# A change to a kernel

A Trainium2 kernel in Tile for eight cores. Each change is traced through the code before it is run; then its result is given, and at the end why.

## The inputs

From the reference program:

~~~python
kernel_name = 'mk_macaron_d2_jaxref_r8_201f1c'
~~~

The reference program's inputs, by name, type and shape, before any split over the cores:

~~~text
L0_attn_hidden_states: bfloat16 [4, 512, 256]
L0_attn_Wq: bfloat16 [256, 1024]
L0_attn_Wk: bfloat16 [256, 1024]
L0_attn_Wv: bfloat16 [256, 256]
L0_attn_Wg: bfloat16 [256, 256]
L0_attn_Wgk0: bfloat16 [256, 16]
L0_attn_Wgk1: bfloat16 [16, 1024]
L0_attn_bgk1: bfloat16 [1024]
L0_attn_g_norm_w: bfloat16 [32]
L0_attn_Wo: bfloat16 [256, 256]
L0_ffn_gate_weight: bfloat16 [64, 256]
L0_ffn_Wg: bfloat16 [64, 176, 256]
L0_ffn_Wu: bfloat16 [64, 176, 256]
L0_ffn_Wd: bfloat16 [64, 256, 176]
L0_ffn_Sg: bfloat16 [352, 256]
L0_ffn_Su: bfloat16 [352, 256]
L0_ffn_Sd: bfloat16 [256, 352]
L1_attn_W_q: bfloat16 [256, 2048]
L1_attn_W_kv_down: bfloat16 [256, 64]
L1_attn_W_kv_up: bfloat16 [64, 2048]
L1_attn_W_o: bfloat16 [2048, 256]
L1_ffn_Wr: bfloat16 [256, 8]
L1_ffn_We: bfloat16 [8, 256, 256]
L1_ffn_be: bfloat16 [8, 256]
~~~

## The kernel

This version passes the check below. Parts that the changes do not touch are left out, as marked.

~~~python
import concourse.bass as bass
from concourse import mybir
BF = mybir.dt.bfloat16
F32 = mybir.dt.float32
I32 = mybir.dt.int32
F16 = mybir.dt.float16
FR = mybir.dt.float32r
AF = mybir.ActivationFunctionType
ALU = mybir.AluOpType
AX = mybir.AxisListType
G8 = [list(range(8))]
A8 = ("core_a", "core_b", "hbm")
STAGE = 99
def input_shard_spec():
    return {
        "L0_attn_hidden_states": (("core_a", "core_b"), "hbm", None),
        "L0_ffn_Wg": (A8, None, None),
        "L0_ffn_Wu": (A8, None, None),
        "L0_ffn_Wd": (A8, None, None),
        "L1_attn_W_q": (None, A8),
        "L1_attn_W_kv_up": (None, A8),
        "L1_attn_W_o": (A8, None),
    }
class K:
    def __init__(self, tc, ins, outs, wp, sp, pp, dp):
        self.tc, self.nc, self.ins, self.outs = tc, tc.nc, ins, outs
        self.wp, self.sp, self.pp, self.dp = wp, sp, pp, dp
        self.pid = tc.nc.partition_id()
    def ps(self, shape, dt=F32, tag="ps", bufs=None):
        kw = {} if bufs is None else {"bufs": bufs}
        return self.pp.tile(shape, dt, tag=tag, name=tag, **kw)
    def w(self, shape, dt, name):
        return self.wp.tile(shape, dt, name=name, tag=name)
    def t(self, shape, dt, name, bufs=None, tag=None):
        kw = {} if bufs is None else {"bufs": bufs}
        return self.sp.tile(shape, dt, name=name, tag=tag or name, **kw)
    def consts0(self):
        nc = self.nc
        g = nc.gpsimd
        self.identf = self.w([128, 128], F32, "identf")
        g.memset(self.identf[:], 1.0)
        g.affine_select(out=self.identf[:], in_=self.identf[:], pattern=[[-1, 128]], compare_op=ALU.is_equal,
                        fill=0.0, base=0, channel_multiplier=1)
        self.eps = self.w([128, 1], F32, "eps")
        g.memset(self.eps[:], 1e-5)
        self.mhalf = self.w([128, 16], F32, "mhalf")
        g.memset(self.mhalf[:], -0.5)
        self.ident = self.w([128, 128], BF, "ident")
        nc.scalar.copy(self.ident[:], self.identf[:])
    def consts(self):
        nc = self.nc
        g = nc.gpsimd
        def tri(name, pattern_step, cm, base, dt=BF):
            t = self.w([128, 128], dt, name)
            g.memset(t[:], 1.0)
            g.affine_select(out=t[:], in_=t[:], pattern=[[pattern_step, 128]], compare_op=ALU.is_ge, fill=0.0,
                            base=base, channel_multiplier=cm)
            return t
        self.Uin = tri("Uin", 1, -1, 0)
# ... lines 60 to 71 left out
        self.Sio = self.w([128, 96], F32, "Sio")
        g.iota(self.Sio[:], pattern=[[1, 96]], base=0, channel_multiplier=0, allow_small_or_imprecise_dtypes=True)
        self.pio = self.w([128, 1], F32, "pio")
        g.iota(self.pio[:], pattern=[[0, 1]], base=0, channel_multiplier=1, allow_small_or_imprecise_dtypes=True)
        self.is95 = self.w([128, 1], F32, "is95")
        g.tensor_scalar(self.is95[:], self.pio[:], 95.0, None, op0=ALU.is_equal)
        self.tokb = self.w([128, 1], F32, "tokb")
        ti = self.w([128, 8], F32, "ti")
        g.iota(ti[:], pattern=[[-2048, 8]], base=0, channel_multiplier=128, allow_small_or_imprecise_dtypes=True)
        g.tensor_tensor(ti[:], ti[:], self.blk[:], op=ALU.mult)
        for h in (4, 2):
            g.tensor_tensor(ti[:, 0:h], ti[:, 0:h], ti[:, h:2 * h], op=ALU.add)
        g.tensor_tensor(self.tokb[:], ti[:, 0:1], ti[:, 1:2], op=ALU.add)
    def consts2(self):
        nc = self.nc
        g = nc.gpsimd
        self.ident16 = self.w([128, 128], F16, "ident16")
        g.tensor_copy(self.ident16[:], self.identf[:])
        self.onesf = self.w([128, 256], F32, "onesf")
        g.memset(self.onesf[:], 1.0)
# ... lines 92 to 97 left out
        self.ebase = self.w([128, 64], F32, "ebase")
        g.iota(self.ebase[:], pattern=[[96, 64]], base=0, channel_multiplier=0, allow_small_or_imprecise_dtypes=True)
        f15 = self.w([128, 15], F32, "f15")
        g.memset(f15[:], 0.0)
        g.memset(f15[:, 0:7], 1.0)
        self.before = self.w([128, 8], F32, "before")
# ... lines 104 to 115 left out
        self.UG = self.w([128, 128], FR, "UG")
        g.tensor_scalar(self.UG[:], ug[:], mid[:], None, op0=ALU.subtract)
        self.zero = self.w([128, 128], FR, "zero")
        g.tensor_scalar(self.zero[:], ug[:], 0.0, None, op0=ALU.mult)
        self.midb = self.w([128, 2], FR, "midb")
        g.tensor_copy(self.midb[:], mid[:].broadcast_to([128, 2]))
# ... lines 122 to 144 left out
    def gate_sync(self, src):
        self.ngate = getattr(self, "ngate", 0) + 1
        d = self.dp.tile([1, src.shape[-1]], src.dtype, name="gate%d" % self.ngate, tag="gate%d" % self.ngate)
        return self.nc.sync.dma_start(out=d[:], in_=src).ins
    def loads1(self):
        nc, I = self.nc, self.ins
        q = nc.sync
        q.dma_start(out=self.sgu[:, 0], in_=I["L0_ffn_Sg"][:].rearrange("(m p) h -> p m h", p=88))
        q.dma_start(out=self.sgu[:, 1], in_=I["L0_ffn_Su"][:].rearrange("(m p) h -> p m h", p=88))
        q.dma_start(out=self.sd, in_=I["L0_ffn_Sd"][:].rearrange("(p j) m -> p j m", j=2))
    def loads_fold(self):
        nc, I = self.nc, self.ins
        self.mWq = self.ldw("L1_attn_W_q", 256)
        self.mWup = self.w([64, 256], BF, "mWup")
        nc.sync.dma_start(out=self.mWup[:], in_=I["L1_attn_W_kv_up"][:])
        self.mWo = self.ldw("L1_attn_W_o", 256)
    def ldw(self, name, n, dt=BF):
        t = self.w([128, 2, n], dt, "w_" + name)
        (self.nc.sync if dt == BF else self.nc.gpsimd).dma_start(
            out=t[:], in_=self.ins[name][:].rearrange("(j p) n -> p j n", p=128))
        return t
    def loads_gla(self, *after):
# ... lines 167 to 172 left out
        V, A = nc.vector.tensor_copy, nc.scalar.copy
        jobs, o = [], 0
        for key, n in (("Wgk0", 16), ("Wgk1", 1024), ("Wv", 256), ("Wg", 256), ("Wo", 256)):
            src = I["L0_attn_" + key]
            if key == "Wgk1":
# ... lines 178 to 181 left out
                o += n
            else:
                t = self.w([128, 2, n], FR, "w_L0_attn_" + key)
                sv = stb[:, o:o + 2 * n].rearrange("p (j n) -> p j n", j=2)
# ... lines 186 to 198 left out
    def late_loads(self):
        with self.tc.issue_after(self.gate_sync(self.x[0:1, 1])):
            self.loads_l1()
    def loads_l1(self):
# ... lines 203 to 208 left out
        q.dma_start(out=self.be[:], in_=I["L1_ffn_be"][:])
        self.We = self.w([128, 8, 2, 256], BF, "We")
        q.dma_start(out=self.We[:], in_=I["L1_ffn_We"][:].rearrange("e (j p) f -> p e j f", p=128))
        g = nc.gpsimd.tensor_copy(self.w([1, 8], F32, "lg_")[:], self.x[0:1, 1, 0:8])
        with self.tc.issue_after(g.ins):
            self.mWkd = ld("L1_attn_W_kv_down", 64, FR)
    def prep_gate(self):
        nc = self.nc
        p = self.ps([128, 2, 64], BF)
        for j in range(2):
            nc.tensor.transpose(p[:, j], self.gw[:, j * 128:(j + 1) * 128], self.ident[:64, :64])
        self.gwT = self.w([128, 2, 64], F32, "gwT")
        nc.scalar.copy(self.gwT[:], p[:])
    def prep_gu(self):
        nc = self.nc
        self.wguT = self.w([128, 8, 2, 2, 2, 88], BF, "wguT")
        for e in range(8):
            p = self.ps([128, 2, 2, 2, 88], BF)
            for gi, src in ((0, self.wg), (1, self.wu)):
                for j in range(2):
                    for mt in range(2):
                        nc.tensor.transpose(p[:, gi, j, mt], src[:, e, mt, j * 128:(j + 1) * 128],
                                            self.ident[:88, :88])
            nc.scalar.copy(self.wguT[:, e], p[:])
    def prep_d(self, es):
        nc = self.nc
        if es[0] == 0:
            self.wdT = self.w([88, 8, 2, 256], BF, "wdT")
        for e in es:
            p2 = self.ps([88, 2, 2, 128], BF)
            for mt in range(2):
                for j in range(2):
                    nc.tensor.transpose(p2[:, mt, j], self.wd[:, e, j, mt * 88:(mt + 1) * 88], self.ident[:])
            nc.scalar.copy(self.wdT[:, e].rearrange("p m (h j) -> p m j h", j=2), p2[:])
    def prep_shared(self):
        nc = self.nc
        self.sguT = self.w([128, 2, 2, 4, 88], BF, "sguT")
        for gi in range(2):
            p = self.ps([128, 2, 4, 88], BF)
            for j in range(2):
                for mt in range(4):
                    nc.tensor.transpose(p[:, j, mt], self.sgu[:, gi, mt, j * 128:(j + 1) * 128], self.ident[:88, :88])
            nc.scalar.copy(self.sguT[:, gi], p[:])
        self.sdT = self.w([88, 4, 256], BF, "sdT")
        p = self.ps([88, 4, 2, 128], BF)
        for mt in range(4):
            for j in range(2):
                nc.tensor.transpose(p[:, mt, j], self.sd[:, j, mt * 88:(mt + 1) * 88], self.ident[:])
        nc.scalar.copy(self.sdT[:].rearrange("p m (h j) -> p m j h", j=2), p[:])
    def prep_mha(self, *after):
# ... lines 259 to 261 left out
        for h in range(2):
            for j in range(2):
                nc.tensor.transpose(p[:, h, j], self.mWq[:, j, h * 128:(h + 1) * 128], self.ident[:])
        nc.any.tensor_copy(WqT[:].rearrange("p h d -> p (h d)"), p[:].rearrange("p h j d -> p (h j d)"))
        WuT = self.w([128, 2, 64], BF, "WuT")
        p = self.ps([128, 2, 64], BF)
        for h in range(2):
            nc.tensor.transpose(p[:, h], self.mWup[:, h * 128:(h + 1) * 128], self.ident[:64, :64])
        nc.any.tensor_copy(WuT[:], p[:])
        fold = self.w([128, 256], FR, "fold")
        fold2 = self.w([128, 256], F16, "fold2")
        p = self.ps([128, 2, 2, 64])
        for j in range(2):
            for h in range(2):
                nc.tensor.matmul(p[:, j, h], lhsT=WqT[:, h, j * 128:(j + 1) * 128], rhs=WuT[:, h], start=True, stop=True)
        nc.any.tensor_copy(fold[:], p[:].rearrange("p j h l -> p (j h l)"))
        p = self.ps([128, 256])
        for h in range(2):
            nc.tensor.matmul(p[h * 64:(h + 1) * 64, :], lhsT=WuT[:, h], rhs=self.mWo[:, h], start=True, stop=True)
        nc.any.tensor_copy(fold2[:], p[:])
        self.myfold, self.myfold2 = fold, fold2
    def share_folds(self):
        self.fold = self.w([128, 8, 256], FR, "foldall")
        self.allgather(self.fold, self.myfold, "f1")
        self.fold2 = self.w([128, 8, 256], F16, "foldall2")
        self.allgather(self.fold2, self.myfold2, "f2")
    def allgather(self, every, mine, stream):
        tc = self.tc
        with tc.collective(replica_groups=G8, shared_outs=[every[:]], sems=1, stream=stream) as cc:
            (s,) = cc.sems
            cc.remote_dma_broadcast_einops(every[:], mine[:], remote_sem=s, repeat="R p f -> S p R f")
            cc.wait_inc(s, 16, acquire=[every[:]])
    def mm(self, out, pairs):
        for i, (l, r) in enumerate(pairs):
            ins = self.nc.tensor.matmul(out, lhsT=l, rhs=r, start=(i == 0), stop=(i == len(pairs) - 1))
        return ins
    def rpow(self, out, var, eps, n):
        ve = self.t([128, n], F32, "ve%d" % n, bufs=2)
        self.nc.vector.tensor_scalar(ve[:], var, eps, None, op0=ALU.add)
        self.nc.gpsimd.tensor_tensor(out, ve[:], self.mhalf[:, :n], op=ALU.pow)
    def ract(self, out, var, eps, n, scale=1.0):
        S = self.nc.scalar
        ve = self.t([128, n], F32, "va%d" % n, bufs=2)
        S.activation(ve[:], var, AF.Ln, bias=self.eps[:], scale=scale)
        S.activation(out, ve[:], AF.Exp, scale=-0.5)
    def layernorm(self, dt, src=None, act=True):
        nc, x = self.nc, self.x if src is None else src
        st = self.t([128, 2, 6], F32, "bnst")
        mv = self.t([128, 2, 2], F32, "bnmv")
        rs = self.t([128, 2], F32, "rstd")
        xn = self.t([128, 2, 256], dt, "xnf")
        for n in range(2):
            nc.vector.bn_stats(st[:, n], x[:, n])
            nc.vector.bn_aggr(mv[:, n], st[:, n])
            (self.ract if act else self.rpow)(rs[:, n:n + 1], mv[:, n, 1:2], 1e-5, 1)
            nc.vector.tensor_scalar(xn[:, n], x[:, n], mv[:, n, 0:1], rs[:, n:n + 1], op0=ALU.subtract, op1=ALU.mult)
        return xn
    def transpose_f32(self, xn, dt=BF):
        nc = self.nc
        p = self.ps([128, 2, 256])
        for n in range(2):
            for j in range(2):
                nc.tensor.transpose(p[:, j, n * 128:(n + 1) * 128], xn[:, n, j * 128:(j + 1) * 128], self.identf[:])
        xT32 = self.t([128, 2, 256], F32, "xT32")
        nc.scalar.copy(xT32[:], p[:])
        xT = self.t([128, 2, 256], dt, "xT")
        nc.vector.tensor_copy(xT[:], p[:])
        return xT32, xT
    def transpose_fr(self, xn, name="xTr"):
        nc = self.nc
        xT = self.t([128, 2, 256], FR, name, tag="xT32")
        for n in range(2):
            p = self.ps([128, 2, 128])
            for j in range(2):
                nc.tensor.transpose(p[:, j], xn[:, n, j * 128:(j + 1) * 128], self.identf[:])
            (nc.vector.tensor_copy if n == 0 else nc.scalar.copy)(xT[:, :, n * 128:(n + 1) * 128], p[:])
        return xT
    def table(self, name, after):
        with self.tc.issue_after(after.ins):
            self.nc.scalar.preload_act_table_set(name)
    def moe(self, layer):
        nc, tc, x = self.nc, self.tc, self.x
        V, S, P = nc.vector, nc.scalar, nc.gpsimd
        hp = layer == 0
        DT = F32 if hp else F16
        HT = BF if hp else F16
        xn = self.layernorm(F32, self.xb if hp else None, act=not hp)
        if hp:
            xnb = xn
        else:
            xnb = self.t([128, 2, 256], F16, "xnb")
            S.copy(xnb[:], xn[:])
# ... lines 354 to 365 left out
        for n in range(2):
            pT = self.ps([128, 2, 128])
            for j in range(2):
                nc.tensor.transpose(pT[:, j], xn[:, n, j * 128:(j + 1) * 128], self.identf[:])
            (V.tensor_copy if n == 0 else S.copy)(xT32[:, :, n * 128:(n + 1) * 128], pT[:])
        for n in range(2):
            for j in range(2):
# ... lines 373 to 384 left out
        for n in range(2):
            V.tensor_scalar(mask[:, n], tmp[:, n], v8[:, n, 5:6], None, op0=ALU.is_ge)
        mall = self.t([128, 8, 128], BF, "mall%d" % layer, tag="mall" if layer else "on")
        with tc.collective(replica_groups=G8, shared_outs=[mall[:]], sems=1, stream="m%d" % layer) as cc:
            (sm_,) = cc.sems
            cc.remote_dma_broadcast_einops(mall[:], mask[:].rearrange("p n e -> p (n e)"), remote_sem=sm_,
# ... lines 391 to 393 left out
        with tc.issue_after(mp.ins):
            dx = self.dp.tile([2048, 256], DT, name="dx%d" % layer, tag="dx%d" % layer)
            with tc.collective(replica_groups=G8, shared_outs=[dx[:]], sems=1, stream="x%d" % layer) as ccx:
                (smx,) = ccx.sems
                ccx.remote_dma_broadcast_einops(dx[:].rearrange("(r n p) d -> p r n d", r=8, p=128), xnb[:],
                                                remote_sem=smx, repeat="R p n d -> S p R n d")
                ccx.wait_inc(smx, 16, acquire=[dx[:]])
        nmx = self.t([128, 2], F32, "nmx")
        V.tensor_scalar(nmx[:], v8[:, :, 0], -1.0, None, op0=ALU.mult)
        ex = self.t([128, 2, 72], F32, "ex")
        sm = self.t([128, 2], F32, "sm")
# ... lines 405 to 418 left out
        M = self.t([128, 8, 16], BF, "M")
        V.tensor_copy(M[:], mall[:].rearrange("p r (n e) -> p (r n) e", n=2)[:, :, bass.ds(self.pid * 8, 8)]
                      .rearrange("p i e -> p e i"))
        pc = self.ps([128, 128])
        nc.tensor.matmul(pc[:], lhsT=M[:].rearrange("p e i -> p (e i)"), rhs=self.Uin[:], start=True, stop=True)
        R = self.t([128, 131], BF, "R")
        V.tensor_copy(R[:, 0:128], pc[:])
# ... lines 426 to 447 left out
        for g0, ne in ((0, 2), (2, 3), (5, 3)):
# ... lines 449 to 461 left out
            for k in range(ne):
                cmp = self.t([96, 128], BF, "cmp", bufs=2)
                V.tensor_scalar(cmp[:], pg[:, k, 0:128], r[:, k:k + 1], 0.0, op0=ALU.is_le, op1=ALU.add,
                                accum_out=jj[:, k:k + 1])
            lastv = V.tensor_tensor(idx[:, g0:g0 + ne], gx[:, :ne, 2], jj[:, :ne], op=ALU.add)
            for e in range(g0, g0 + ne):
                lastg = P.indirect_dma_start(buf[:, e], None, dx[:], bass.IndirectOffsetOnAxis(ap=idx[:, e:e + 1], axis=0))
        if hp:
            self.prep_d([0, 1, 2, 3])
        do = self.dp.tile([6144, 256], DT, name="do%d" % layer, tag="do%d" % layer)
        dov = do[:].rearrange("(r e s) h -> s r e h", r=8, s=96)
        ob = self.t([96, 8, 256], DT, "ob", tag="T4")
        idm = self.identf if hp else self.ident16
        bTs, aTs = {}, {}
        def ex_t(e):
            pt = self.ps([128, 2, 96], DT)
            for j in range(2):
                nc.tensor.transpose(pt[:, j], buf[:, e, j * 128:(j + 1) * 128], idm[:96, :96])
            bT = self.t([128, 2, 96], HT, "bT", bufs=3)
            bTs[e] = [bT]
            if hp:
                (V.tensor_copy if e < 2 else S.copy)(bT[:], pt[:])
                bTl = self.t([128, 2, 96], BF, "bTl", bufs=3)
                V.tensor_tensor(bTl[:], pt[:], bT[:], op=ALU.subtract)
                bTs[e].append(bTl)
            else:
                V.tensor_copy(bT[:], pt[:])
        def ex_gu(e):
            p = self.ps([88, 2, 2, 96])
            for gi in range(2):
                for mt in range(2):
                    self.mm(p[:, gi, mt], [(self.wguT[:, e, gi, j, mt], bp[:, j]) for j in range(2) for bp in bTs[e]])
            sg = self.t([88, 2, 96], F32, "sg", bufs=2)
            S.activation(sg[:], p[:, 0], AF.Silu)
            a = self.t([88, 2, 96], HT, "a", bufs=3)
            aTs[e] = [a]
            if hp:
                a32 = self.t([88, 2, 96], F32, "a32", bufs=2)
                V.tensor_tensor(a32[:], sg[:], p[:, 1], op=ALU.mult)
                S.copy(a[:], a32[:])
                al = self.t([88, 2, 96], BF, "al", bufs=3)
                V.tensor_tensor(al[:], a32[:], a[:], op=ALU.subtract)
                aTs[e].append(al)
            else:
                V.tensor_tensor(a[:], sg[:], p[:, 1], op=ALU.mult)
        with tc.collective(replica_groups=G8, shared_outs=[do[:]], sems=1, stream="o%d" % layer) as cc:
            (sm_,) = cc.sems
            def ex_d(e):
                p = self.ps([96, 256])
                lp = self.mm(p[:], [(ap[:, mt], self.wdT[:, e, mt]) for mt in range(2) for ap in aTs[e]])
                ls = S.copy(ob[:, e], p[:])
                if e in (0, 2, 4, 6, 7):
                    f = e - 1 if e in (2, 4, 6) else e
                    cc.remote_dma_broadcast_einops(dov[:, :, f:e + 1], ob[:, f:e + 1], remote_sem=sm_,
                                                   repeat="R s e h -> S s R e h", exact_deps=True)
                return lp, ls
            with tc.manual_schedule(engines={mybir.EngineType.PE}):
                for i in range(8 + 2):
                    if i < 8:
                        ex_t(i)
                    if hp and 2 <= i < 6:
                        self.prep_d([i + 2])
                    if 1 <= i < 9:
# ... lines 525 to 527 left out
            with tc.issue_after(lastv.ins):
# ... lines 529 to 535 left out
                for r in range(8):
                    for n in range(2):
                        nc.tensor.matmul(pp_[:], lhsT=self.ones[:], rhs=mw[:, r, n * 64:(n + 1) * 64].unsqueeze(1).broadcast_to([128, 2, 64]),
                                         start=(r == 0 and n == 0), stop=False)
                nc.tensor.matmul(pp_[:, 1], lhsT=self.ones[:], rhs=mask[:, 0], start=False, stop=False, skip_group_check=True)
                nc.tensor.matmul(pp_[:], lhsT=self.Ust[:], rhs=mask[:], start=False, stop=True)
                sl = self.t([128, 2, 64], F32, "sl")
                V.scalar_tensor_tensor(sl[:], pp_[:], 95.0, self.ebase[:].unsqueeze(1).broadcast_to([128, 2, 64]), op0=ALU.min, op1=ALU.add)
# ... lines 544 to 552 left out
            with tc.issue_after(lastp.ins), tc.issue_after(lasts.ins):
# ... lines 554 to 558 left out
                if hp:
                    V.tensor_tensor(xTl[:], xT32[:], xT[:], op=ALU.subtract)
                xparts = [xT, xTl] if hp else [xT]
                aS = self.t([88, 4, 256], HT, "aS", tag="gate")
                aSl = self.t([88, 4, 256], BF, "aSl", tag="v")
                for mt in range(4):
                    p = self.ps([88, 2, 256])
                    for gi in range(2):
                        self.mm(p[:, gi], [(self.sguT[:, gi, j, mt], xp[:, j]) for j in range(2) for xp in xparts])
                    sg = self.t([88, 256], F32, "sgS", bufs=2)
                    self.lastsilu = S.activation(sg[:], p[:, 0], AF.Silu)
                    if hp:
                        a32 = self.t([88, 256], F32, "aS32", bufs=2)
                        V.tensor_tensor(a32[:], sg[:], p[:, 1], op=ALU.mult)
                        S.copy(aS[:, mt], a32[:])
                        V.tensor_tensor(aSl[:, mt], a32[:], aS[:, mt], op=ALU.subtract)
                    else:
                        V.tensor_tensor(aS[:, mt], sg[:], p[:, 1], op=ALU.mult)
                pS = self.ps([128, 2, 256])
                for n in range(2):
                    self.mm(pS[:, n], [(ap[:, mt, n * 128:(n + 1) * 128], self.sdT[:, mt])
                                       for mt in range(4) for ap in ([aS, aSl] if hp else [aS])])
                V.scalar_tensor_tensor(x[:], pS[:], 0.5, self.xb[:] if hp else x[:], op0=ALU.mult, op1=ALU.add)
            cc.wait_inc(sm_, 80, acquire=[do[:]])
        if hp:
            g = self.gate_sync(do[0:1, 0:64])
            with tc.issue_after(g):
                self.loads_gla()
            with tc.issue_after(lasts.ins), tc.issue_after(lastp.ins):
                self.prep_mha()
        self.table("natural_log_exp_and_others", self.lastsilu)
        yk = self.t([128, 12, 256], DT, "yk", tag="T2")
        for n in range(2):
            for k in range(6):
                P.indirect_dma_start(yk[:, n * 6 + k], None, do[:], bass.IndirectOffsetOnAxis(ap=ik[:, n, k:k + 1], axis=0))
                V.scalar_tensor_tensor(x[:, n], yk[:, n * 6 + k], wk[:, n, k:k + 1], x[:, n], op0=ALU.mult, op1=ALU.add)
    def gla(self):
        nc, tc, x = self.nc, self.tc, self.x
        V, S, P = nc.vector, nc.scalar, nc.gpsimd
        xn = self.layernorm(F32)
        xT = self.transpose_fr(xn)
        pz = self.ps([16, 256])
        for j in range(2):
            nc.tensor.matmul(pz[:], lhsT=self.Wgk0[:, j], rhs=xT[:, j], start=(j == 0), stop=(j == 1))
        z1 = self.t([17, 256], FR, "z1")
        P.tensor_copy(z1[:], self.onesf[0:17, :])
        lz = V.tensor_copy(z1[0:16, :], pz[:])
        lzp = P.tensor_copy(self.t([1, 8], F32, "lzp")[:], z1[0:1, 0:8].bitcast(F32))
        with tc.issue_after(lzp.ins):
            self.share_folds()
        gd = self.t([128, 2, 1024], FR, "gd", tag="T3")
        qq = self.t([128, 8, 256], FR, "qq", tag="T5")
        kk = self.t([128, 8, 256], FR, "kk", tag="T4")
        v = self.t([128, 2, 256], FR, "v")
        e12 = self.t([128, 8, 2, 2], F32, "e12")
        kt = self.t([128, 2, 8, 128], FR, "kt", tag="T6")
        send = self.t([128, 256], F32, "send")
        s1 = self.t([128, 8, 32], F32, "s1")
        s2 = self.t([128, 8, 32], F32, "s2")
        S1m = self.t([128, 8, 32], F32, "S1m")
        cf = self.t([128, 4, 8], F32, "cf")
        gate = self.t([128, 2, 256], F32, "gate")
        gth = self.t([128, 2, 256], F32, "gth", tag="sq")
        AT = self.t([128, 2, 8, 128], FR, "AT", tag="T7")
        def bc(ap):
            return ap.unsqueeze(2).broadcast_to([128, 8, 32])
        def proj(dst, w, h2, scale, eng):
            p = self.ps([128, 2, 256])
            for hh in range(2):
                h = h2 * 2 + hh
                for j in range(2):
                    nc.tensor.matmul(p[:, hh], lhsT=w[:, j, h * 128:(h + 1) * 128], rhs=xT[:, j], start=(j == 0), stop=(j == 1))
            if scale is None:
                eng.tensor_copy(dst[:, h2 * 2:h2 * 2 + 2], p[:])
            else:
                eng.tensor_scalar(dst[:, h2 * 2:h2 * 2 + 2], p[:], scale, None, op0=ALU.mult)
        def own(w):
            p = self.ps([128, 2, 256])
            for n in range(2):
                for j in range(2):
                    nc.tensor.matmul(p[:, n], lhsT=xT[:, j, n * 128:(n + 1) * 128], rhs=w[:, j], start=(j == 0), stop=(j == 1))
            return p
        ENs, EPs = {}, {}
        def gcum(h2):
            pG = self.ps([128, 2, 2, 128])
            for hh in range(2):
                for n in range(2):
                    h = h2 * 2 + hh
                    nc.tensor.matmul(pG[:, hh, n], lhsT=gd[:, n, h * 128:(h + 1) * 128], rhs=self.UG[:], start=True, stop=True)
            EN = self.t([128, 2, 256], F32, "EN", bufs=3, tag="ab")
            S.activation(EN[:].rearrange("p h t -> p (h t)"), pG[:].rearrange("p h n t -> p (h n t)"), AF.Exp, scale=-1.0)
            V.tensor_tensor(kk[:, h2 * 2:h2 * 2 + 2], kk[:, h2 * 2:h2 * 2 + 2], EN[:], op=ALU.mult)
            EPs[h2] = pG
        def gpos(h2):
            EP = self.t([128, 2, 256], F32, "EP", bufs=2, tag="PT")
            S.activation(EP[:].rearrange("p h t -> p (h t)"), EPs[h2][:].rearrange("p h n t -> p (h n t)"), AF.Exp)
            V.tensor_copy(e12[:, h2 * 2:h2 * 2 + 2, :, 1], EP[:].rearrange("p h (n t) -> p h n t", n=2)[:, :, :, 127])
            (P if h2 % 2 == 0 else V).tensor_tensor(qq[:, h2 * 2:h2 * 2 + 2], qq[:, h2 * 2:h2 * 2 + 2], EP[:], op=ALU.mult)
        def gmid(h2):
            for h in (2 * h2, 2 * h2 + 1):
                for n in range(2):
                    nc.tensor.matmul(pm[:, h, n], lhsT=gd[:, n, h * 128:(h + 1) * 128], rhs=self.midb[:], start=True, stop=True)
        def ktr(h2):
            p = self.ps([128, 2, 2, 128])
            for n in range(2):
                for hh in range(2):
                    nc.tensor.transpose(p[:, n, hh], kk[:, h2 * 2 + hh, n * 128:(n + 1) * 128].bitcast(F32), self.identf[:])
            S.copy(kt[:, :, h2 * 2:h2 * 2 + 2], p[:])
        with tc.manual_schedule(engines={mybir.EngineType.PE}):
            for c in range(2):
                for n in range(2):
                    p = self.ps([128, 512])
                    nc.tensor.matmul(p[:], lhsT=z1[:, n * 128:(n + 1) * 128], rhs=self.Wgk1[:, c * 512:(c + 1) * 512], start=True, stop=True)
                    ab = self.t([128, 512], F32, "ab", bufs=3)
                    S.activation(ab[:], p[:], AF.Abs)
                    S.activation(ab[:], ab[:], AF.Exp, scale=-1.0)
                    S.activation(ab[:], ab[:], AF.Ln, bias=1.0)
                    V.scalar_tensor_tensor(gd[:, n, c * 512:(c + 1) * 512], p[:], 0.0, ab[:], op0=ALU.min, op1=ALU.subtract)
            for h2 in range(4):
                proj(kk, self.Wk, h2, None, V)
            V.tensor_copy(v[:], own(self.Wv)[:])
            for h2 in range(4):
                proj(qq, self.Wq, h2, 128.0 ** -0.5, V)
            for h2 in range(4):
                gcum(h2)
                if h2 == 1:
                    pm = self.ps([128, 8, 2, 2])
                if h2 >= 1:
                    gmid(h2 - 1)
            for h2 in range(4):
                ktr(h2)
                if h2 == 1:
                    gmid(3)
                    S.activation(e12[:, :, :, 0], pm[:, :, :, 0], AF.Exp)
                gpos(h2)
            V.tensor_tensor(cf[:, 0], e12[:, :, 0, 1], e12[:, :, 1, 0], op=ALU.mult)
            V.tensor_tensor(cf[:, 1], cf[:, 0], e12[:, :, 1, 1], op=ALU.mult)
            V.tensor_scalar(cf[:, 2], e12[:, :, 0, 0], self.odd[:], None, op0=ALU.mult)
            V.tensor_tensor(cf[:, 3], cf[:, 2], cf[:, 0], op=ALU.mult)
            pu = self.ps([128, 2, 8, 32])
            for n in range(2):
                for h in range(8):
                    nc.tensor.matmul(pu[:, n, h], lhsT=kt[:, n, h], rhs=v[:, n, h * 32:(h + 1) * 32], start=True, stop=True)
            V.tensor_tensor(s1[:], pu[:, 0], bc(cf[:, 1]), op=ALU.mult)
            V.tensor_tensor(s2[:], pu[:, 1], bc(e12[:, :, 1, 1]), op=ALU.mult)
            V.tensor_tensor(send[:].rearrange("p (h d) -> p h d", h=8), s1[:], s2[:], op=ALU.add)
            sall = self.t([128, 8, 256], F32, "sall", tag="coll")
            self.allgather(sall, send, "st")
            V.tensor_tensor(S1m[:], pu[:, 0], bc(cf[:, 0]), op=ALU.mult)
            p = own(self.Wg)
            V.tensor_copy(gate[:], p[:])
            V.tensor_scalar(gth[:], p[:], -80.0, None, op0=ALU.max)
            S.activation(gth[:], gth[:], AF.Exp, scale=-1.0)
            S.activation(gth[:], gth[:], AF.Ln, bias=1.0)
            S.activation(gth[:], gth[:], AF.Exp, scale=-1.0)
            po = self.ps([128, 2, 8, 32])
            nc.tensor.matmul(po[:].rearrange("p n h d -> p (n h d)"), lhsT=self.zero[:], rhs=gd[:, 0, 0:512], start=True, stop=True)
            for n in range(2):
                for h4 in range(2):
                    p = self.ps([128, 4, 128])
                    for hh in range(4):
                        h = h4 * 4 + hh
                        nc.tensor.matmul(p[:, hh], lhsT=kk[:, h, n * 128:(n + 1) * 128], rhs=qq[:, h, n * 128:(n + 1) * 128], start=True, stop=True)
                    V.tensor_tensor(AT[:, n, h4 * 4:h4 * 4 + 4], p[:], self.Uin[:].unsqueeze(1).broadcast_to([128, 4, 128]), op=ALU.mult)
            for n in range(2):
                for h in range(8):
                    nc.tensor.matmul(po[:, n, h], lhsT=AT[:, n, h], rhs=v[:, n, h * 32:(h + 1) * 32], start=False, stop=True, skip_group_check=True)
            V.tensor_tensor(gate[:], gate[:], gth[:], op=ALU.mult)
            V.tensor_tensor(gate[:].rearrange("p n (h d) -> p (n h) d", d=32), gate[:].rearrange("p n (h d) -> p (n h) d", d=32),
                            self.gnw[:].unsqueeze(1).broadcast_to([128, 16, 32]), op=ALU.mult)
            st = self.t([128, 2, 8, 32], FR, "st")
            ta = self.t([128, 8, 32], F32, "ta")
            sv = sall[:].rearrange("p (b o) (h d) -> p b o h d", o=2, h=8)[:, bass.ds(self.pid // 2, 1), 0].rearrange("p b h d -> p (b h) d")
            V.tensor_tensor(st[:, 0], sv, bc(cf[:, 2]), op=ALU.mult)
            V.tensor_tensor(ta[:], sv, bc(cf[:, 3]), op=ALU.mult)
            V.tensor_tensor(st[:, 1], ta[:], S1m[:], op=ALU.add)
            sq = self.t([128, 2, 8, 32], F32, "sq")
            on = self.t([128, 2, 8, 32], F32, "on")
            ms = self.t([128, 2, 8], F32, "ms")
            rr = self.t([128, 2, 8], F32, "rr")
            ob = self.t([128, 2, 256], F32, "og", tag="xnf")
            oT = self.t([128, 2, 256], FR, "oT", tag="xT32")
            for n in range(2):
                for h in range(8):
                    nc.tensor.matmul(po[:, n, h], lhsT=qq[:, h, n * 128:(n + 1) * 128], rhs=st[:, n, h], start=False, stop=True,
                                     skip_group_check=True)
            for n in range(2):
                S.activation(sq[:, n].rearrange("p h d -> p (h d)"), po[:, n].rearrange("p h d -> p (h d)"), AF.Square)
                V.tensor_tensor(on[:, n].rearrange("p h d -> p (h d)"), po[:, n].rearrange("p h d -> p (h d)"), gate[:, n], op=ALU.mult)
            for n in range(2):
                V.tensor_reduce(ms[:, n], sq[:, n], axis=AX.X, op=ALU.add)
                self.ract(rr[:, n], ms[:, n], 1e-5, 8, scale=1.0 / 32)
            for n in range(2):
                V.tensor_tensor(ob[:, n].rearrange("p (h d) -> p h d", h=8), on[:, n], bc(rr[:, n]), op=ALU.mult)
                p = self.ps([128, 2, 128])
                for j in range(2):
                    nc.tensor.transpose(p[:, j], ob[:, n, j * 128:(j + 1) * 128], self.identf[:])
                (V.tensor_copy if n == 0 else S.copy)(oT[:, :, n * 128:(n + 1) * 128], p[:])
            for n in range(2):
                p = self.ps([128, 256])
# ... lines 759 to 761 left out
    def ffn1(self, last=False):
        nc, tc, x = self.nc, self.tc, self.x
        V, S, P = nc.vector, nc.scalar, nc.gpsimd
# ... lines 765 to 788 left out
        for n in range(2):
            nc.tensor.transpose(pt[:, n * 128:(n + 1) * 128], gt[:, n], self.identf[:])
        gT = self.t([8, 256], F16, "gT")
        S.copy(gT[:], pt[:])
        pa = self.ps([128, 2, 256])
        zs = self.t([128, 2, 4, 256], F16, "zs", tag="T6")
        for n in range(2):
            for e2 in range(4):
                p = self.ps([128, 2, 256])
                for i in range(2):
                    for j in range(2):
                        nc.tensor.matmul(p[:, i], lhsT=xT[:, j, n * 128:(n + 1) * 128], rhs=self.We[:, e2 * 2 + i, j], start=(j == 0), stop=(j == 1))
                V.scalar_tensor_tensor(x[:, n], p[:, 0], gt[:, n, e2 * 2:e2 * 2 + 1], x[:, n], op0=ALU.mult, op1=ALU.add)
                S.activation(zs[:, n, e2], p[:, 1], AF.Copy, scale=gt[:, n, e2 * 2 + 1:e2 * 2 + 2])
        for n in range(2):
            nc.tensor.matmul(pa[:, n], lhsT=gT[:, n * 128:(n + 1) * 128], rhs=self.be[:], start=True, stop=False)
            for e2 in range(4):
                nc.tensor.matmul(pa[:, n], lhsT=self.ident16[:], rhs=zs[:, n, e2], start=False, stop=(e2 == 3))
            V.tensor_tensor(x[:, n], x[:, n], pa[:, n], op=ALU.add)
    def mha(self):
        nc, tc, x = self.nc, self.tc, self.x
        V, S, P = nc.vector, nc.scalar, nc.gpsimd
# ... lines 811 to 826 left out
        for k in range(4):
            nc.tensor.transpose(p[:, k], kT[0:64, k // 2, (k % 2) * 128:(k % 2) * 128 + 128].bitcast(F32), self.identf[:64, :64])
        V.tensor_copy(va[:, :, 0:64], p[:])
        qa = self.t([65, 16, 256], FR, "qa", tag="T1")
        for r in range(8):
            p = self.ps([64, 2, 256])
            for hh in range(2):
                for j in range(2):
                    nc.tensor.matmul(p[:, hh], lhsT=self.fold[:, r, j * 128 + hh * 64:j * 128 + hh * 64 + 64], rhs=xT[:, j], start=(j == 0), stop=(j == 1))
            (S.copy if r % 2 else V.tensor_copy)(qa[0:64, 2 * r:2 * r + 2], p[:])
        sc = 128.0 ** -0.5
        on = self.t([128, 2, 16, 64], F16, "on16", tag="T7")
# ... lines 839 to 841 left out
        def pass1(h):
            if h % 2 == 0:
                mxs[h // 2] = self.t([128, 2, 2], F32, "mx", bufs=2)
            mx = mxs[h // 2]
            for n in range(2):
                p = self.ps([128, 512])
                nc.tensor.matmul(p[:], lhsT=qa[0:64, h, n * 128:(n + 1) * 128], rhs=kf, start=True, stop=True)
                V.tensor_reduce(mx[:, h % 2, n:n + 1], p[:], axis=AX.X, op=ALU.max, negate=True)
        def maxrow(g):
            pt = self.ps([4, 128])
            nc.tensor.transpose(pt[:], mxs[g][:].rearrange("p h n -> p (h n)"), self.identf[:])
            mT = self.t([4, 128], FR, "mT", bufs=2)
            S.copy(mT[:], pt[:])
            nc.sync.dma_start(out=qa[64:65, g * 2:g * 2 + 2].bitcast(F32).rearrange("o h (n t) -> o (h n) t", n=2), in_=mT[:].bitcast(F32))
        def pass2(h):
            PTs[h] = self.t([128, 4, 256], F16, "PT", bufs=2)
            for k2 in range(2):
                p = self.ps([128, 2, 256])
                for k in range(2):
                    nc.tensor.matmul(p[:, k], lhsT=kT[:, k2, k * 128:(k + 1) * 128], rhs=qa[:, h], start=True, stop=True)
                S.activation(PTs[h][:, k2 * 2:k2 * 2 + 2], p[:], AF.Exp, scale=sc)
        def av(h):
            if h % 2 == 0:
                pos[h // 2] = self.ps([128, 2, 2, 65])
            po = pos[h // 2]
            for n in range(2):
                for k in range(4):
                    nc.tensor.matmul(po[:, n, h % 2], lhsT=PTs[h][:, k, n * 128:(n + 1) * 128], rhs=va[:, k], start=(k == 0), stop=(k == 3))
            if h % 2 == 1:
                rc = self.t([128, 2, 2], F32, "rc", bufs=2)
                V.reciprocal(rc[:], po[:, :, :, 64])
                V.tensor_tensor(on[:, :, h - 1:h + 1], po[:, :, :, 0:64], rc[:].unsqueeze(3).broadcast_to([128, 2, 2, 64]), op=ALU.mult)
        def otr(r):
            p = self.ps([128, 2, 128], F16)
            for n in range(2):
                nc.tensor.transpose(p[:, n], on[:, n, r * 2:r * 2 + 2].rearrange("p h l -> p (h l)"), self.ident16[:])
            S.copy(oT[:, r], p[:].rearrange("p n t -> p (n t)"))
        L = 5
        hot = self.ps([128, 512])
        with tc.manual_schedule(engines={mybir.EngineType.PE}):
            for s in range(16 + L + 4):
                for w in (512, 512) if s < L + 1 else (256,):
                    nc.tensor.matmul(hot[:, 0:w], lhsT=self.ident[:], rhs=self.We[:, 0].rearrange("p j f -> p (j f)")[:, 0:w], start=True, stop=True)
                if s < 16:
                    pass1(s)
                if s >= 2 and s % 2 == 0 and s <= 16:
                    maxrow(s // 2 - 1)
                if 0 <= s - L < 16:
                    pass2(s - L)
                if 0 <= s - L - 1 < 16:
                    av(s - L - 1)
                h = s - L - 3
                if h >= 1 and h % 2 == 1 and h < 16:
                    otr(h // 2)
        p = self.ps([128, 2, 256])
        for n in range(2):
            for r in range(8):
                nc.tensor.matmul(p[:, n], lhsT=oT[:, r, n * 128:(n + 1) * 128], rhs=self.fold2[:, r], start=(r == 0), stop=(r == 7))
            V.tensor_tensor(x[:, n], x[:, n], p[:, n], op=ALU.add)
    def finish(self):
        nc = self.nc
        xo = self.t([128, 512], BF, "xo", tag="xTl")
        nc.vector.tensor_copy(xo[:], self.x[:].rearrange("p n d -> p (n d)"))
        xa = self.t([128, 8, 512], BF, "xa", tag="coll")
        self.allgather(xa, xo, "out")
        o = self.outs[0][:].rearrange("b (h n p) d -> p (b h) n d", h=2, p=128)
        xv = xa[:].rearrange("p r (n d) -> p r n d", n=2)
        nc.sync.dma_start(out=o[:, 0:4], in_=xv[:, 0:4])
        nc.scalar.dma_start(out=o[:, 4:8], in_=xv[:, 4:8])
def kernel(tc, ins, outs):
    nc = tc.nc
    with (
        tc.sbuf_pool(name="wp", bufs=1) as wp,
        tc.sbuf_pool(name="sp", bufs=1) as sp,
        tc.psum_pool(name="pp", bufs=8) as pp,
        tc.tile_pool(name="dp", bufs=1, space=bass.MemoryType.DRAM) as dp,
    ):
        k = K(tc, ins, outs, wp, sp, pp, dp)
        k.loads0()
        k.consts0()
        for i, f in enumerate([lambda: k.moe(0), lambda: (k.late_loads(), k.gla()), lambda: k.moe(1), k.ffn1, k.mha, k.ffn1]):
            if i < STAGE:
                f()
        k.finish()
~~~

## The check

Each version is built for the chip and then run in the instruction-level simulator with its race detector on. The run must end, and the outputs must be finite and agree with the reference within bounds. A version can fail by a data race, a semaphore race, a deadlock, NaN or inf, wrong values, a read of memory that it has not written, or a refusal by the build. The simulator fills memory that was never written with NaN and refuses most reads of bytes that still belong to an earlier tile. Tile gives a tile its slot at its first write; tiles of one tag take their slots in the order in which the code first writes them, while other ready work may be reordered; a deadlock over slots is found when the kernel is built.

## Change 1, to the kernel above

~~~diff
--- before.py
+++ after.py
@@ -26,6 +26,7 @@
         self.tc, self.nc, self.ins, self.outs = tc, tc.nc, ins, outs
         self.wp, self.sp, self.pp, self.dp = wp, sp, pp, dp
         self.pid = tc.nc.partition_id()
+        self.hot = self.ps([128, 512], tag="hot", bufs=1)
     def ps(self, shape, dt=F32, tag="ps", bufs=None):
         kw = {} if bufs is None else {"bufs": bufs}
         return self.pp.tile(shape, dt, tag=tag, name=tag, **kw)
@@ -291,6 +292,10 @@
             (s,) = cc.sems
             cc.remote_dma_broadcast_einops(every[:], mine[:], remote_sem=s, repeat="R p f -> S p R f")
             cc.wait_inc(s, 16, acquire=[every[:]])
+    def warm(self, k, rhs=None):
+        for _ in range(k):
+            self.nc.tensor.matmul(self.hot[:], lhsT=self.ident[:], rhs=self.wguT[:, 0].rearrange("p g j m c -> p (g j m c)")[:, 0:512] if rhs is None else rhs,
+                                  start=True, stop=True)
     def mm(self, out, pairs):
         for i, (l, r) in enumerate(pairs):
             ins = self.nc.tensor.matmul(out, lhsT=l, rhs=r, start=(i == 0), stop=(i == len(pairs) - 1))
@@ -591,6 +596,11 @@
         for n in range(2):
             for k in range(6):
                 P.indirect_dma_start(yk[:, n * 6 + k], None, do[:], bass.IndirectOffsetOnAxis(ap=ik[:, n, k:k + 1], axis=0))
+                if DT == F32:
+                    self.warm(2, yk[:, n * 6 + k].bitcast(BF))
+                else:
+                    for _ in range(4):
+                        nc.tensor.matmul(self.hot[:, 0:256], lhsT=self.ident16[:], rhs=yk[:, n * 6 + k], start=True, stop=True)
                 V.scalar_tensor_tensor(x[:, n], yk[:, n * 6 + k], wk[:, n, k:k + 1], x[:, n], op0=ALU.mult, op1=ALU.add)
     def gla(self):
         nc, tc, x = self.nc, self.tc, self.x
@@ -699,6 +709,8 @@
             for n in range(2):
                 for h in range(8):
                     nc.tensor.matmul(pu[:, n, h], lhsT=kt[:, n, h], rhs=v[:, n, h * 32:(h + 1) * 32], start=True, stop=True)
+                    if h % 4 == 3 and n == 0:
+                        self.warm(2)
             V.tensor_tensor(s1[:], pu[:, 0], bc(cf[:, 1]), op=ALU.mult)
             V.tensor_tensor(s2[:], pu[:, 1], bc(e12[:, :, 1, 1]), op=ALU.mult)
             V.tensor_tensor(send[:].rearrange("p (h d) -> p h d", h=8), s1[:], s2[:], op=ALU.add)
@@ -711,6 +723,7 @@
             S.activation(gth[:], gth[:], AF.Exp, scale=-1.0)
             S.activation(gth[:], gth[:], AF.Ln, bias=1.0)
             S.activation(gth[:], gth[:], AF.Exp, scale=-1.0)
+            self.warm(2)
             po = self.ps([128, 2, 8, 32])
             nc.tensor.matmul(po[:].rearrange("p n h d -> p (n h d)"), lhsT=self.zero[:], rhs=gd[:, 0, 0:512], start=True, stop=True)
             for n in range(2):
@@ -723,6 +736,9 @@
             for n in range(2):
                 for h in range(8):
                     nc.tensor.matmul(po[:, n, h], lhsT=AT[:, n, h], rhs=v[:, n, h * 32:(h + 1) * 32], start=False, stop=True, skip_group_check=True)
+                    if h % 4 == 3:
+                        self.warm(1)
+            self.warm(6)
             V.tensor_tensor(gate[:], gate[:], gth[:], op=ALU.mult)
             V.tensor_tensor(gate[:].rearrange("p n (h d) -> p (n h) d", d=32), gate[:].rearrange("p n (h d) -> p (n h) d", d=32),
                             self.gnw[:].unsqueeze(1).broadcast_to([128, 16, 32]), op=ALU.mult)
@@ -877,11 +893,10 @@
                 nc.tensor.transpose(p[:, n], on[:, n, r * 2:r * 2 + 2].rearrange("p h l -> p (h l)"), self.ident16[:])
             S.copy(oT[:, r], p[:].rearrange("p n t -> p (n t)"))
         L = 5
-        hot = self.ps([128, 512])
         with tc.manual_schedule(engines={mybir.EngineType.PE}):
             for s in range(16 + L + 4):
                 for w in (512, 512) if s < L + 1 else (256,):
-                    nc.tensor.matmul(hot[:, 0:w], lhsT=self.ident[:], rhs=self.We[:, 0].rearrange("p j f -> p (j f)")[:, 0:w], start=True, stop=True)
+                    nc.tensor.matmul(self.hot[:, 0:w], lhsT=self.ident[:], rhs=self.We[:, 0].rearrange("p j f -> p (j f)")[:, 0:w], start=True, stop=True)
                 if s < 16:
                     pass1(s)
                 if s >= 2 and s % 2 == 0 and s <= 16:
@@ -913,7 +928,7 @@
     with (
         tc.sbuf_pool(name="wp", bufs=1) as wp,
         tc.sbuf_pool(name="sp", bufs=1) as sp,
-        tc.psum_pool(name="pp", bufs=8) as pp,
+        tc.psum_pool(name="pp", bufs=7) as pp,
         tc.tile_pool(name="dp", bufs=1, space=bass.MemoryType.DRAM) as dp,
     ):
         k = K(tc, ins, outs, wp, sp, pp, dp)
~~~

### Trace

1. The hunks, in order.
 - `__init__`: `self.hot = self.ps([128, 512], tag="hot", bufs=1)`, one F32 PSUM tile under its own tag.
 - `warm(k, rhs=None)`: k matmuls into `self.hot`, lhsT `self.ident` (BF), rhs a 512-column view of `self.wguT[:, 0]` or a given operand.
 - `moe` tail: after each of 12 gathers, 2 matmuls on `yk[:, n * 6 + k].bitcast(BF)` (layer 0) or 4 on the F16 `yk` slice (layer 1).
 - `gla`: `warm(2)` twice within the `pu` loop, `warm(2)` before `po`, `warm(1)` four times within the `po` loop, then `warm(6)`.
 - `mha`: the local `hot` is removed and `self.hot` is used.
 - `kernel`: the `pp` default goes from 8 to 7.

2. PSUM space. Tag `ps` takes 7 slots and tag `hot` takes 1. Both are padded to a bank, giving 7 + 1 = 8 banks of 2 KiB. [128, 512] F32 is 2048 bytes, exactly one bank. The Trainium skill's page on PSUM gives 8 banks per partition, so the sum fits exactly. `self.pp` is assigned before `self.hot` is made, so the call in `__init__` is valid.

3. Can seven `ps` slots deadlock in `gla`? Tiles in first-write order from `gcum`, with the slots numbered as if they were taken in turn: pG0 s0, pG1 s1, pm s2 (first written by `gmid(0)` after `gcum(1)`), pG2 s3, pG3 s4. Then `ktr(0)` would take s5 and `ktr(1)` s6. `ktr(2)` would take s0, which pG0 holds until the Exp of `gpos(0)` reads it; that read is written before `ktr(2)` and needs only Scalar. `ktr(3)` would take s1, freed after `gpos(1)`. `pu` would take s2, freed by the `e12[:, :, :, 0]` activation at h2 == 1, after `gmid(3)`. The `self.Wg` projection would take s3 and `po` s4, freed after `gpos(2)` and `gpos(3)`. The AT tiles would take s5, s6, s0, s1, released by the four Scalar copies of `ktr`. The transposes of `ob` would take s2, whose last reader is `S1m`, and s3, read by `gate` and `gth`. No tile would take a slot whose holder waits on it or on a tile after it, so this closes.

4. Seven slots elsewhere. In `mha` the old `hot` lived in one of 8 `ps` slots through the loop, leaving 7; now `hot` has its own bank and `ps` has 7. Middle trip s = 9: `pass1(9)` uses short-lived tiles, `pass2(4)` two, `av(3)` finishes `pos[1]`, and `h` = 1 runs `otr(0)`. Only `pos` persists across trips. In the printed part of `moe`, `ex_t`, `ex_gu` and `ex_d` each take one tile whose readers follow at once, while `pp_` and `pS` are each consumed by a Vector op. Some lines of `moe` and `mha` are left out, so the full live count there cannot be formed; nothing printed holds seven.

5. Can `start=True` into `hot` disturb open accumulations? `po` is opened by the `self.zero` matmul and then accumulated with `start=False`, with `warm(1)` after h = 3 and h = 7 for each n. The Trainium skill's PSUM page says a first matmul clears `has_written` over its own 2 KiB bank and the quadrants it writes. `hot` fills a bank alone, so `po` keeps its bits. `pu` uses `start=True` per head and sits in another bank. Closed.

6. Who writes `hot`, and who reads it? Every writer is a TensorE matmul and no line reads `self.hot`. Matmuls start and complete in program order on that engine, and all are full-array ones from partition 0 (K=128, M=128), so there are no differing row tiles. No cross-engine collision and no stale read arise.

7. Operand `wguT`. Shape [128, 8, 2, 2, 2, 88]; `[:, 0]` flattened has 2*2*2*88 = 704 columns, of which 0:512 is taken. It is BF, matching `self.ident`. `prep_gu` writes all 704 with `nc.scalar.copy(self.wguT[:, e], p[:])`, before `ex_gu` of layer 0 uses it. The values are weight copies and finite. `gla` runs after `moe(0)`, so the attribute exists. Closed.

8. Operand in layer 1. `yk` has dtype F16 there, slice [128, 256]; `self.ident16` is F16 and `hot[:, 0:256]` matches. The values are real gathered expert outputs. `ident16` is already the transpose identity `idm` in layer 1. The gather fills all 128 partitions before the matmul through the dependency on `yk`. Closed.

9. Operand in layer 0. `DT = F32 if hp else F16`, so `yk` is [128, 12, 256] F32; a slice is [128, 256] F32, and `.bitcast(BF)` gives [128, 512]. The width fits `hot`, the dtypes match and the alignment is legal. First trip n=0, k=0 uses slot 0; a middle trip n=1, k=0 uses slot 6; the last, n=1, k=5, uses slot 11. Each is ordered behind its gather.

10. What values does that view hold? The question is whether both halves are sane bf16 numbers. The high half of an F32 is its truncation to bf16 and is finite. The low half is the bottom 16 mantissa bits, read as sign, 8 exponent bits and 7 mantissa bits. The rows come from `ls = S.copy(ob[:, e], p[:])`, where `p` is an fp32 PSUM sum over 88 x 2 products of `a`, `al` and `wdT`, and `ob` is F32. Nothing rounds it to bf16, so the low bits are effectively arbitrary.

11. Count for the first trip: 128 x 256 = 32768 low halves. An exponent field of eight ones (low bits 7 to 14 all set) occurs about once in 256, giving about 128 patterns that decode as NaN or inf, and over 1500 across the twelve gathers. Low halves that decode as huge finite values are common too.

12. What does the matmul do with them? `lhsT=self.ident` multiplies each column's 128 entries by one 1 and 127 zeros. Zero times inf or NaN is NaN, so any column containing such a half becomes NaN in all 128 rows of `hot`. Nothing consumes these, so `x` and the outputs stay right: `V.scalar_tensor_tensor(x[:, n], yk[:, n * 6 + k], ...)` reads the F32 view. The non-finite value therefore appears as a matmul operand and result on the way, not in an output.

13. Is an unread NaN a failure? The check names finite outputs, and its failure list says NaN or inf without limiting it to outputs. The passing code keeps intermediates finite even where infinity would be harmless: `V.tensor_scalar(gth[:], p[:], -80.0, None, op0=ALU.max)` precedes Exp, Ln and Exp. This is suggestive, not proof; the Trainium skill does not say how a simulator treats it.

14. Removed block: the old `hot` had no wait or reader, so nothing is lost with it.

15. Weighing. Slots, banks, shapes, accumulation bits and ordering close. The single open fault is the layer 0 bitcast, which makes NaN in `hot` on essentially every schedule at the first gathers. If non-finite intermediates are flagged, this is met in `moe(0)`, ahead of everything else; if only outputs are judged, the version passes. The forecast is a NaN on the way.

Verdict before the run: it produces NaN or inf (chance of passing: 35 in 100).

### Result

The version produced NaN or inf.

~~~text
concourse.bass_interp.WorkerFailure: Worker process crashed during simulation: 1 (exit code 1), 3 (exit code 1), 6 (exit code 1), 7 (exit code 1)
Worker 1 raised bass_rust.NonfiniteError: yk_1048 has 127 nan elements, 0.19378662109375%
(The other workers' errors are in this exception's `raised`, and on stderr.)
~~~

## Trying a fix

Steps 10 to 12 found this fault. The message is Worker 1's: 127 NaN elements in `yk_1048`, or 0.19378662109375% of 65536, which is the 128 by 512 view made by `.bitcast(BF)`. The low halves need to leave the operand; reading `yk` as F32 supplies that.

~~~diff
--- before.py
+++ after.py
@@ -598,5 +598,6 @@
                 P.indirect_dma_start(yk[:, n * 6 + k], None, do[:], bass.IndirectOffsetOnAxis(ap=ik[:, n, k:k + 1], axis=0))
                 if DT == F32:
-                    self.warm(2, yk[:, n * 6 + k].bitcast(BF))
+                    for _ in range(2):
+                        nc.tensor.matmul(self.hot[:, 0:256], lhsT=self.identf[:], rhs=yk[:, n * 6 + k], start=True, stop=True)
                 else:
                     for _ in range(4):
~~~

Both operands are now F32, so each gathered number is read whole and stays finite, and the identity product is finite too. The 256 output columns fit the bank of `hot`; slots and banks are unchanged, and each matmul still follows its gather. The other warming operands are finite BF or F16 data of matching dtype. The remaining risk is an ordering fault in left-out lines that the early stop in layer 0 hid; it looks small. Chance of passing: 88 in 100.

The patched version passed the check.

The run confirms that reading `yk` as F32 in layer 0 clears the check; the patched version was not run on a chip. The patch removes the non-finite operand that the check reported; no output depended on it. It gives up the bf16 form and the 512-column width of those 12 pairs of warming matmuls, and leaves the `rhs` argument of `warm` unused. Taking the high bf16 half of each element in the same line is another possible place, not tried. The other warming hunks were not tested alone.

## Why change 1 failed

The deciding rule comes from the message: the simulator refuses a matmul operand that decodes as non-finite in the dtype in which it is read, even though nothing reads `self.hot`. Before the change no matmul took `yk`; its reader was `V.scalar_tensor_tensor`, in the tile's own dtype.

On a chip only the checker objects: `hot` has a bank to itself, no line reads it, and `V.scalar_tensor_tensor` uses the F32 view, so the outputs would be unaffected (not run).

The trace in hindsight. The forecast before the first run was right, and steps 9 to 11 decided it. Step 12 put the non-finite value in operand and result; the message names the operand, so the report comes at the read. The result settles step 13's doubt for the operand alone: a non-finite operand fails the check even if nothing reads the product. Step 4 left the full live counts of `moe` and `mha` open because of left-out lines; the patched version keeps the `hot` bank and seven `ps` slots and passed, so that doubt is settled. One count is short: step 10's "88 x 2 products" leaves out the split into `a` and `al`, which makes four matmuls over 88 rows, 88 x 2 x 2 products; its conclusion about the low bits stands. Step 12 overstates one case: a column whose only non-finite half is an inf gives that inf in its own row of `hot` and NaN in the other 127 rows, so the column is still non-finite.

To carry over. When a change bitcasts F32 data to bf16 for a matmul, check the low halves as numbers: where their bits are effectively arbitrary, about one in 256 decodes as NaN or inf, and this simulator rejects a non-finite operand even if nothing reads the result.
